# A change to a kernel

A Trainium2 kernel in raw Bass. Each change is traced through the code before it is run; then its result is given, and at the end why.

## The inputs

The reference program's inputs, by name, type and shape:

~~~text
L0_attn_x: float32 [8, 256, 128]
L0_attn_ln_g: float32 [128]
L0_attn_ln_b: float32 [128]
L0_attn_w1_w: float32 [128, 128]
L0_attn_w1_b: float32 [128]
L0_attn_v1_w: float32 [128, 128]
L0_attn_v1_b: float32 [128]
L0_attn_w2_w: float32 [128, 128]
L0_attn_w2_b: float32 [128]
L0_attn_conv_w: float32 [128, 1, 3]
L0_attn_A_log: float32 [128, 16]
L0_attn_D_skip: float32 [128]
L0_attn_W_dt: float32 [128, 128]
L0_attn_b_dt: float32 [128]
L0_attn_W_B: float32 [128, 16]
L0_attn_W_C: float32 [128, 16]
L0_ffn_Wqkv: float32 [6, 128, 3072]
L0_ffn_q_scale: float32 [6, 64]
L0_ffn_k_scale: float32 [6, 64]
L0_ffn_Wo: float32 [6, 1024, 128]
L0_ffn_ln_g: float32 [6, 128]
L0_ffn_ln_b: float32 [6, 128]
L0_ffn_W1: float32 [6, 128, 682]
L0_ffn_b1: float32 [6, 682]
L0_ffn_W2: float32 [6, 341, 128]
L0_ffn_b2: float32 [6, 128]
~~~

## The kernel

This version passes the check below. Parts that the changes do not touch are left out, as marked.

~~~python
from contextlib import ExitStack
import numpy as np
import concourse.bass as bass
from concourse import mybir
F32 = mybir.dt.float32
BF16 = mybir.dt.bfloat16
F32R = mybir.dt.float32r
ALU = mybir.AluOpType
ACT = mybir.ActivationFunctionType
AX = mybir.AxisListType
P = 128
BATCH, SEQ = 8, 256
HEADS, DH = 16, 64
PAIRS = HEADS // 2
WIN = 32
NWIN = SEQ // WIN
CHUNK_SEQS = 2
COLS = CHUNK_SEQS * SEQ
CHUNKS = BATCH // CHUNK_SEQS
TOKENS = BATCH * SEQ
DEPTH = 6
INNER = HEADS * DH
HIDDEN = int(P * 4 * 2 / 3)
HIDDEN_CUTS = [(a, min(P, HIDDEN - a)) for a in range(0, HIDDEN, P)]
STATES = 16
QK_SCALE = 8.0
EPS = 1e-5
SUBSTEPS = PAIRS
RING = 12
SCORES_LAG = SUBSTEPS + 2
PROBS_LAG = SCORES_LAG + 1
VALUES_LAG = SCORES_LAG + 2
V_LAG = 5
GROUPS = HEADS // 4
ITEM_WINS = CHUNK_SEQS * NWIN
NORM_ROWS = 2 * GROUPS
C_IDENT, C_CENTER, C_MEAN, C_SUMSEL = 0, P, 2 * P, 2 * P + 1
C_TABLES = C_SUMSEL + 64
C_STAY = C_TABLES + 4 * SEQ
C_MASK = C_STAY
C_SPREAD = C_MASK + NWIN * 2 * WIN
C_END = C_SPREAD + GROUPS * P
HEAD_ORDER = [32 * f + 16 * q + r for q in range(2) for f in range(2) for r in range(16)]
PARTNER = [(i + 16) % 32 for i in range(32)]
V_QS, V_QSR, V_KS, V_KSR, V_G, V_B, V_B2, V_BA, V_BG, V_END = 0, 1, 2, 3, 4, 5, 6, 7, 10, 13
M_G, M_B, M_W1B, M_V1B, M_W2B, M_D, M_BDT, M_CONV, M_ALOG, M_END = 0, 1, 2, 3, 4, 5, 6, 7, 10, 26
def norm_row(p, which):
    return 32 * (2 * (p % 2) + which) + 2 * (p // 2)
class Signal:
    def __init__(self, sem):
        self.sem, self.count = sem, 0
    def next(self, by=1):
        self.count += by
        return (self.sem, self.count)
class Queue:
    def __init__(self):
        self.ops, self.seen = [], {}
    def __call__(self, make, after=(), signal=None, by=1):
        for event in after:
# ... lines 60 to 62 left out
            if self.seen.get(sem, 0) < value:
                self.seen[sem] = value
                self.ops.append(lambda e, s=sem, v=value: e.wait_ge(s, v))
        if make is None:
            return None
# ... lines 68 to 70 left out
        event = signal.next(by)
        self.ops.append(lambda e: make(e).then_inc(signal.sem, by))
        return event
    def run(self, e):
        for op in self.ops:
            op(e)
def macaron_kernel(nc, x_in, consts_in, vec_in, mvec_in, wqkv_in, wo_in, w1_in, w2_in,
                   mw_in, wb_in, out):
    ctx = ExitStack()
    with ctx:
        def sb(name, shape, dt=F32):
            return ctx.enter_context(nc.sbuf_tensor(name, shape, dt))
        def bank(name):
            return ctx.enter_context(nc.psum_tensor(name, [P, COLS], F32))
        def sig(name):
            return Signal(ctx.enter_context(nc.semaphore(name)))
        consts = sb("consts", [P, C_STAY])
        ident = consts[:, C_IDENT:C_IDENT + P]
# ... lines 89 to 98 left out
        wqk_hi = sb("wqk_hi", [P, PAIRS, 2 * P], F32R)
        wqk_lo = sb("wqk_lo", [P, PAIRS, 2 * P], F32R)
# ... lines 101 to 107 left out
        qk_ring = [sb("q_ring", [P, RING, COLS]), sb("k_ring", [P, RING, COLS])]
        v_buf = sb("v_buf", [P, 2, 2 * NWIN, 4 * DH])
# ... lines 110 to 125 left out
        base_dram = nc.dram_tensor("base_dram", [P, TOKENS], F32).ap()
        proj = [bank("proj_q"), bank("proj_k")]
        scores = bank("scores")
        attp = [bank("attp0"), bank("attp1")]
        sums = bank("sums")
# ... lines 131 to 133 left out
        def S(name):
            if name not in by_name:
                by_name[name] = sig(name)
            return by_name[name]
        def barrier():
            for q in (pe, dve, act, pool, sp):
                q(None, [(s.sem, s.count) for s in by_name.values() if s.count])
        gen_state = {"n": 0, "read": [None, None]}
        def take_bank():
            i = gen_state["n"] % 2
            gen_state["n"] += 1
            return i, general[i], gen_state["read"][i]
        def bank_read(i, event):
            gen_state["read"][i] = event
        ev_const = sp(lambda e: e.dma_start(consts[:, :], consts_in[:, 0:C_STAY]), signal=S("consts_loaded"), by=16)
# ... lines 149 to 161 left out
        ev = None
# ... lines 163 to 172 left out
        last = {"centered_read": None, "rstd_read": None, "var_t_read": None}
        def norm_center(src, ready):
            i, g, free = take_bank()
            ev = pe(lambda e: e.matmul(g[:, :], center, src, start=True, stop=True),
                    [free, ready], signal=S("ln_centered"))
            ev = dve(lambda e: e.tensor_copy(centered[:, :], g[:, :]),
                     [ev, last["centered_read"]], signal=S("ln_center_kept"))
            bank_read(i, ev)
            return pool(lambda e: e.tensor_tensor(rstd[:, :], centered[:, :], centered[:, :], ALU.mult),
                        [ev, last["rstd_read"]], signal=S("ln_squared"))
        def norm_var(squared):
            i, g, free = take_bank()
            ev = pe(lambda e: e.matmul(g[:, :], mean, rstd[:, :], start=True, stop=True),
                    [free, squared], signal=S("ln_var"))
            ev = dve(lambda e: e.tensor_scalar(rstd[:, :], g[:, :], EPS, None, ALU.add),
                     [ev], signal=S("ln_var_kept"))
            bank_read(i, ev)
            ev = dve(lambda e: e.transpose(var_t.rearrange("p w k -> p (w k)"), rstd[:, :]),
                     [ev, last["var_t_read"]], signal=S("ln_var_turned"))
            return dve(lambda e: e.reciprocal(var_t[:, :, 0:1], var_t[:, :, 0:1]), [ev], signal=S("ln_inv"))
        def norm_root(inv):
            ev = act(lambda e: e.activation(var_t[:, :, 0:1], var_t[:, :, 0:1], ACT.Sqrt), [inv],
                     signal=S("ln_rstd"))
            ev = dve(lambda e: e.transpose(rstd[:, :], var_t[:, :, 0:1].broadcast_to([P, ITEM_WINS, WIN])),
                     [ev], signal=S("ln_rstd_turned"))
            last["var_t_read"] = ev
            return ev
        def norm_apply(ev, dst, gain=None, bias=None, dst_free=()):
            to = dst if gain is None else centered[:, :]
            ev = pool(lambda e: e.tensor_tensor(to, centered[:, :], rstd[:, :], ALU.mult),
                      [ev, *dst_free], signal=S("ln_scaled"))
            last["rstd_read"] = last["centered_read"] = ev
            if gain is not None:
                ev = pool(lambda e: e.tensor_scalar(dst, centered[:, :], gain, bias, ALU.mult, ALU.add),
                          [ev], signal=S("ln_affine"))
                last["centered_read"] = ev
            return ev
        xs_read = [None] * CHUNKS
        def shift_tokens(c, ready, x_wait=None):
            src = x[:, c * COLS:(c + 1) * COLS].rearrange("p (s t) -> p s t", s=CHUNK_SEQS)
            dst = xs[:, c * CHUNK_SEQS:(c + 1) * CHUNK_SEQS, :]
            act(lambda e: e.activation(dst[0:64, :, :], src[0:64, :, :], ACT.Copy),
                [ready, xs_read[c], ev_zero])
            return act(lambda e: e.activation(dst[64:P, :, 1:SEQ], src[64:P, :, 0:SEQ - 1], ACT.Copy),
                       signal=S("shifted_tokens"))
# ... lines 218 to 230 left out
        def stack(xs_ready):
# ... lines 232 to 245 left out
            def load_tables(layer):
                for which in range(2):
                    w_ready["sin", layer, which] = pool(
                        lambda e, which=which: e.tensor_scalar(sin_scaled[:, which, :], tables[:, 2 * which + 1, :],
                        vcol(layer, V_QSR + 2 * which), None, ALU.mult),
                        [slot_free["sin"][which], ev_vec, ev_const], signal=S("sin_scaled"))
            def load_v(layer):
                i = vround["n"] % 2
                vround["n"] += 1
                w_ready["wv", layer] = (i, sp(lambda e: e.dma_start(wv[:, i, :], wqkv_in[layer][:, 2 * INNER:]),
                                              [slot_free["wv"][i]], signal=S(f"wv{i}_loaded"), by=16))
            def load_wo(layer):
                src = wo_in[layer].rearrange("(p d) n -> d p n", d=P)
                w_ready["wo", layer] = sp(lambda e: e.dma_start(wo[:, :, :], src), [slot_free["wo"]],
                                          signal=S("wo_loaded"), by=16)
            def load_w1(layer):
                w_ready["w1", layer] = sp(lambda e: e.dma_start(w1[:, :], w1_in[layer]), [slot_free["w1"]],
                                          signal=S("w1_loaded"), by=16)
            def load_w2(layer):
                full = len(HIDDEN_CUTS) - 1
                src = w2_in[layer][0:full * P, :].rearrange("(j d) n -> d j n", d=P)
                sp(lambda e: e.dma_start(w2[:, 0:full, :], src), [slot_free["w2"]],
                   signal=S("w2_loaded"), by=16)
                a, n = HIDDEN_CUTS[-1]
                w_ready["w2", layer] = sp(lambda e: e.dma_start(w2[0:n, full, :], w2_in[layer][a:a + n, :]),
                                          signal=S("w2_loaded"), by=16)
            def vcol(layer, i):
                return vec[:, layer * V_END + i:layer * V_END + i + 1]
            def split_tokens(n):
                c, r = items[n][1], n % 2
                src = xs[:, c * CHUNK_SEQS:(c + 1) * CHUNK_SEQS, :].rearrange("p s t -> p (s t)")
                ev = act(lambda e: e.activation(xs_hi[:, r, :], src, ACT.Copy), [x_state[c], misc["xs_parts"][r]],
                         signal=S("xs_hi_made"))
                state[n]["xs"] = dve(lambda e: e.tensor_tensor(xs_lo[:, r, :], src, xs_hi[:, r, :].bitcast(F32),
                                     ALU.subtract), [ev], signal=S("xs_lo_made"))
# ... lines 281 to 294 left out
                def by_seq(a):
                    return a.rearrange("p (s t) -> p s t", s=CHUNK_SEQS)
                def both(a):
                    return a.unsqueeze(1).broadcast_to([P, CHUNK_SEQS, SEQ])
# ... lines 299 to 313 left out
            def sum_squares(n, couple):
                for j in range(4):
                    p, which = 2 * couple + j // 2, j % 2
                    sel = consts[:, C_SUMSEL + 30 - 2 * couple:C_SUMSEL + 62 - 2 * couple]
                    wait = [state[n]["sq", p, which]]
                    if couple == 0:
                        wait += [misc["sums_read"], ev_const]
                    ev = pe(lambda e, j=j, sel=sel: e.matmul(sums[32 * j:32 * j + 32, :], sel,
                            squares[:, j, :], start=(couple == 0), stop=(couple == PAIRS // 2 - 1)),
                            wait, signal=S("squares_summed") if j == 3 else None)
                misc["squares"] = [ev] * 4
                state[n]["sums"] = ev
            def invert_norms(n):
                ev = dve(lambda e: e.tensor_scalar(inv_norm[:, :], sums[:, :], 1e-24, None, ALU.max),
                         [state[n]["sums"], misc["inv_read"]], signal=S("sums_kept"))
                misc["sums_read"] = ev
                ev = dve(lambda e: e.transpose(norm_t.rearrange("p w h -> p (w h)"), inv_norm[:, :]),
                         [ev, misc["norm_t_read"]], signal=S("sums_turned"))
                used = norm_t[:, :, 0:NORM_ROWS]
                ev = dve(lambda e: e.reciprocal(used, used), [ev], signal=S("sums_inverted"))
                state[n]["inverted"] = ev
# ... lines 335 to 346 left out
            def turn_k_norms(n):
                ev = dve(lambda e: e.transpose(inv_norm[:, :], norm_t.rearrange("p w h -> p (w h)")),
                         [state[n]["k_root"]], signal=S("k_norms_turned"))
                misc["norm_t_read"] = state[n]["k_turned"] = ev
            def split_k_norms(n):
                ev = state[n]["k_turned"]
                ev = act(lambda e: e.activation(inv_hi[:, :], inv_norm[:, :], ACT.Copy),
                                         [ev, misc["inv_parts_read"]], signal=S("inv_hi_made"))
                state[n]["inv"] = misc["inv_read"] = dve(
                    lambda e: e.tensor_tensor(inv_lo[:, :], inv_norm[:, :], inv_hi[:, :].bitcast(F32), ALU.subtract),
                    [ev], signal=S("inv_lo_made"))
# ... lines 358 to 410 left out
            def spread_keys(y):
                return y.unsqueeze(2).broadcast_to([P, NWIN, 2 * WIN])
# ... lines 413 to 436 left out
            def attend_exp(n, s):
                y = probs[:, s % 2, :]
                state[n]["exp", s] = act(lambda e: e.activation(y, y, ACT.Exp), [state[n]["scaled", s]],
                                         signal=S("exponent"))
            def attend_probs(n, s):
                b = s % 2
                def cube(y):
                    return y.rearrange("p (w k) -> p w k", w=NWIN)
                ev = dve(lambda e: e.tensor_reduce(row_sum[:, b, :], cube(probs[:, b, :]), AX.X, ALU.add),
                         [state[n]["exp", s]], signal=S("row_sum"))
                ev = dve(lambda e: e.reciprocal(row_sum[:, b, :], row_sum[:, b, :]), [ev], signal=S("row_inv"))
                state[n]["p", s] = pool(lambda e: e.tensor_tensor(cube(probs[:, b, :]), cube(probs[:, b, :]),
                                        spread_keys(row_sum[:, b, :]), ALU.mult), [ev], signal=S("probs_done"))
            def attend_turn(n, s):
                b = s % 2
                ev = dve(lambda e: e.transpose(probs_t[:, b, :], probs[:, b, :]),
                         [state[n]["p", s], misc["probs_t_read"][b]], signal=S("probs_turned"))
                misc["probs_read"][b] = ev
                state[n]["pt", s] = ev
            def attend_values(n, s, blocks, done):
                group, seq = s // CHUNK_SEQS, s % CHUNK_SEQS
                b = s % 2
                for kb in blocks:
                    width = 2 * WIN if kb < NWIN - 1 else WIN
                    for h in range(4):
# ... lines 462 to 465 left out
                        ev = pe(lambda e, o=o, lhs=lhs, rhs=rhs, kb=kb: e.matmul(o, lhs, rhs, start=(kb == 0),
                                stop=True, skip_group_check=True),
                                [state[n]["pt", s], state[n]["v", (seq + 1) * NWIN // 2 - 1], *misc["attp"]],
                                signal=S("valued") if end else None)
                if not done:
                    return
                misc["probs_t_read"][b] = ev
                v_read[n % 2] = ev
                for j in range(2):
                    to = att[:, 2 * group + j, seq * SEQ:(seq + 1) * SEQ]
                    k = act(lambda e, j=j, to=to: e.activation(to, attp[j][:, 0:SEQ], ACT.Copy),
                            [ev, att_read[2 * group + j]], signal=S("att_kept"))
                    misc["attp"][j] = k
                state[n]["att"] = k
            def project_out(n, pairs):
                layer, c = items[n]
                i, g, free = take_bank()
                for p in pairs:
                    ev = pe(lambda e, p=p: e.matmul(g[:, :], wo[:, p, :], att[:, p, :], start=(p == pairs[0]),
                                                    stop=(p == pairs[-1])),
                            [free, w_ready["wo", layer], state[n]["att"]],
                            signal=S("out_projected") if p == pairs[-1] else None)
                for p in pairs:
                    att_read[p] = ev
                slot_free["wo"] = ev
                xc = x[:, c * COLS:(c + 1) * COLS]
                ev = dve(lambda e: e.tensor_tensor(xc, xc, g[:, :], ALU.add), [ev, x_state[c]],
                         signal=S("att_added"))
                bank_read(i, ev)
                if pairs[-1] < PAIRS - 1:
                    x_state[c] = ev
                    return
                x_state[c] = shift_tokens(c, ev)
                if c == CHUNKS - 1 and layer + 1 < DEPTH:
                    load_wo(layer + 1)
            def ffn_center(n):
                c = items[n][1]
                rhs = xs[:, c * CHUNK_SEQS:(c + 1) * CHUNK_SEQS, :]
                state[n]["lnsq"] = norm_center(rhs, x_state[c])
                xs_read[c] = (S("ln_centered").sem, S("ln_centered").count)
            def ffn_var(n):
                state[n]["lninv"] = norm_var(state[n]["lnsq"])
            def ffn_root(n):
                state[n]["lnroot"] = norm_root(state[n]["lninv"])
            def ffn_norm(n):
                layer = items[n][0]
                state[n]["xn"] = norm_apply(state[n]["lnroot"], centered[:, :], vcol(layer, V_G), vcol(layer, V_B))
            def ffn_gate(n, j):
                layer = items[n][0]
                a, m = HIDDEN_CUTS[j]
                i, g, free = take_bank()
                ev = pe(lambda e: e.matmul(g[0:m, :], w1[:, HIDDEN + a:HIDDEN + a + m], centered[:, :],
                        start=True, stop=True), [free, w_ready["w1", layer], state[n]["xn"]], signal=S("gate_done"))
                ev = act(lambda e: e.activation(hidden[0:m, j, :], g[0:m, :], ACT.Gelu,
                         bias=vcol(layer, V_BG + j)[0:m, :]), [ev, misc["hidden_read"]], signal=S("gelu_done"))
                bank_read(i, ev)
                state[n]["gate", j] = ev
            def ffn_value(n, j):
                layer = items[n][0]
                a, m = HIDDEN_CUTS[j]
                i, g, free = take_bank()
                ev = pe(lambda e: e.matmul(g[0:m, :], w1[:, a:a + m], centered[:, :], start=True, stop=True),
                        [free], signal=S("value_done"))
                last["centered_read"] = slot_free["w1"] = ev
                ev = dve(lambda e: e.scalar_tensor_tensor(out=hidden[0:m, j, :], in0=g[0:m, :],
                         scalar=vcol(layer, V_BA + j)[0:m, :], in1=hidden[0:m, j, :], op0=ALU.add, op1=ALU.mult),
                         [ev, state[n]["gate", j]], signal=S("hidden_done"))
                bank_read(i, ev)
                state[n]["hidden"] = ev
                if j == len(HIDDEN_CUTS) - 1 and items[n][1] == CHUNKS - 1 and layer + 1 < DEPTH:
                    load_w1(layer + 1)
            def ffn_out(n):
                layer, c = items[n]
                i, g, free = take_bank()
                for j, (a, m) in enumerate(HIDDEN_CUTS):
                    ev = pe(lambda e, j=j, m=m: e.matmul(g[:, :], w2[0:m, j, :], hidden[0:m, j, :],
                            start=(j == 0), stop=(j == len(HIDDEN_CUTS) - 1)),
                            [free, w_ready["w2", layer], state[n]["hidden"]],
                            signal=S("ffn_done") if j == len(HIDDEN_CUTS) - 1 else None)
                misc["hidden_read"] = slot_free["w2"] = ev
                xc = x[:, c * COLS:(c + 1) * COLS]
                ev = dve(lambda e: e.scalar_tensor_tensor(out=xc, in0=g[:, :], scalar=vcol(layer, V_B2), in1=xc,
                         op0=ALU.add, op1=ALU.add), [ev, x_state[c]], signal=S("ffn_added"))
                bank_read(i, ev)
                x_state[c] = shift_tokens(c, ev)
                if c == CHUNKS - 1 and layer + 1 < DEPTH:
                    load_w2(layer + 1)
            load_v(0)
# ... lines 554 to 559 left out
            N = len(items)
# ... lines 561 to 565 left out
            after_k = {-3: [lambda n: project_out(n, (0, 1))], -1: [lambda n: project_out(n, (2, 3))]}
            end = {6: [ffn_var]}
            def stage_c(t, pieces):
                for k, stages in pieces.items():
                    n = (t - k) // SUBSTEPS - 2
                    if (t - k) % SUBSTEPS == 0 and 0 <= n < N:
                        for stage in stages:
                            stage(n)
            def at(t, lag):
                n, p = divmod(t - lag, SUBSTEPS)
                return (n, p) if 0 <= n < N else None
            for t in range(SUBSTEPS * (N + 3) + 6):
                n, p = divmod(t, SUBSTEPS)
                now = at(t, 0)
                if p == 0 and now and n and items[n][1] == 0:
                    load_tables(items[n][0])
                stage_c(t, early)
                norms_due = p == 1 and 0 <= n - 1 < N
                if norms_due:
                    invert_norms(n - 1)
                if scores_at := at(t, SCORES_LAG):
                    attend_scores(*scores_at)
                if p % 2 == 0:
                    m, couple = (n, p // 2 - 1) if p else (n - 1, PAIRS // 2 - 1)
                    if 0 <= m < N and couple >= 0:
                        sum_squares(m, couple)
                if now:
# ... lines 593 to 595 left out
                    project(n, p, 0)
                if scores_at and p % 2 == 0:
                    spread_k_norms(scores_at[0], scores_at[1] // 2)
                if v_at := at(t, V_LAG):
# ... lines 600 to 610 left out
                if values_at := at(t, VALUES_LAG):
                    attend_values(*values_at, range(0, NWIN // 2), False)
                stage_c(t, middle)
                stage_c(t, late)
                if values_at:
                    attend_values(*values_at, range(NWIN // 2, NWIN), True)
                if norms_due:
                    split_k_norms(n - 1)
# ... lines 619 to 623 left out
                if scores_at:
                    attend_exp(*scores_at)
                stage_c(t, end)
                if now:
                    layer, c = items[n]
                    if c == CHUNKS - 1 and layer + 1 < DEPTH:
                        load_pair(layer + 1, p)
                        if p == 0:
                            load_v(layer + 1)
                if now and n < N - 1 and p == SUBSTEPS - 2:
                    state[n + 1] = {}
                    split_tokens(n + 1)
            return x_state
        def layer_norm(c, ready, dst, gain=None, bias=None):
            sq = norm_center(x[:, c * COLS:(c + 1) * COLS], ready)
            return norm_apply(norm_root(norm_var(sq)), dst, gain, bias)
        def half_step(ready, load_first):
            stored = [sp(lambda e, c=c: e.dma_start(base_dram[:, c * COLS:(c + 1) * COLS],
                      x[:, c * COLS:(c + 1) * COLS]), [ready[c]], signal=S("base_stored"), by=16)
                      for c in range(CHUNKS)]
            xs_ready = []
            for c in range(CHUNKS):
                ev = layer_norm(c, ready[c], x[:, c * COLS:(c + 1) * COLS]) if False else None
                sq = norm_center(x[:, c * COLS:(c + 1) * COLS], ready[c])
                ev = norm_apply(norm_root(norm_var(sq)), x[:, c * COLS:(c + 1) * COLS], dst_free=[stored[-1]])
                xs_ready.append(shift_tokens(c, ev))
            ends = stack(xs_ready)
            done = []
            for c in range(CHUNKS):
                base = qk_ring[0][:, c, :]
                ev = sp(lambda e, c=c, base=base: e.dma_start(base, base_dram[:, c * COLS:(c + 1) * COLS]),
                        [stored[-1], *ring_read[0]], signal=S(f"base{c}_loaded"), by=16)
                xc = x[:, c * COLS:(c + 1) * COLS]
                done.append(dve(lambda e, xc=xc, base=base: e.scalar_tensor_tensor(out=xc, in0=xc, scalar=0.5,
                            in1=base, op0=ALU.mult, op1=ALU.add), [ev, ends[c]], signal=S("half_added")))
                for w in (0, 1):
                    ring_read[w] = [done[-1]] * RING
            return done
        def scan_block():
            barrier()
            pool_a = [qk_ring[0][:, i, :] for i in range(RING)]
            pool_b = [qk_ring[1][:, i, :] for i in range(RING)]
            xn, u, z, dt, dtu, acc, e1, ln1, gate, corr = pool_a[:10]
            decay = [pool_b[0], pool_b[1]]
            drive = [pool_b[2], pool_b[3]]
            hstate = [pool_b[4], pool_b[5]]
            hc = [pool_b[6], pool_b[7]]
            padded = v_buf[:, 0, 0:3, :].rearrange("p w c -> p (w c)")[:, 0:CHUNK_SEQS * (SEQ + 2)]\
                .rearrange("p (s t) -> p s t", s=CHUNK_SEQS)
            mw = v_buf[:, 1, 0:2, :].rearrange("p w c -> p (w c)")[:, 0:4 * P].rearrange("p (m n) -> p m n", m=4)
            wbc = v_buf[:, 1, 2, 0:2 * STATES]
            mvec = v_buf[:, 1, 3, 0:M_END]
            neg_a = v_buf[:, 1, 4, 0:STATES]
            def mcol(i):
                return mvec[:, i:i + 1]
            sp(lambda e: e.dma_start(mw, mw_in.rearrange("m d n -> d m n")), signal=S("m_loaded"), by=16)
            sp(lambda e: e.dma_start(wbc, wb_in), signal=S("m_loaded"), by=16)
            ev_m = sp(lambda e: e.dma_start(mvec, mvec_in), signal=S("m_loaded"), by=16)
            act(lambda e: e.activation(neg_a, mvec[:, M_ALOG:M_ALOG + STATES], ACT.Exp), [ev_m],
                signal=S("m_a"))
            ev_a = act(lambda e: e.mul(neg_a, neg_a, -1.0), [(S("m_a").sem, S("m_a").count)], signal=S("m_a"))
            ev_pad = pool(lambda e: e.memset(padded, 0.0), signal=S("m_pad"))
            acc_read = dtu_read = None
            rd = {"drive": [None, None], "hc": [None, None], "h": [None, None], "decay": [None, None]}
            done = []
            chain = S("m_dve")
            def D(make, after=()):
                return dve(make, [*after, (chain.sem, chain.count)] if chain.count else after, signal=chain)
            for c in range(CHUNKS):
                xc = x[:, c * COLS:(c + 1) * COLS]
                prev = done[-1] if done else None
                ev = layer_norm(c, prev, xn)
                sq = norm_center(xn, ev)
                ev = norm_apply(norm_root(norm_var(sq)), xn, mcol(M_G), mcol(M_B))
                def linear(m, rhs, ready):
                    i, g, free = take_bank()
                    return i, g, pe(lambda e: e.matmul(g[:, :], mw[:, m, :], rhs, start=True, stop=True),
                                    [free, ready, ev_m], signal=S("m_linear"))
                ev_xn = ev
                i, g, ev = linear(0, xn, ev_xn)
                g3 = g[:, :].rearrange("p (s t) -> p s t", s=CHUNK_SEQS)
                ev = D(lambda e, g3=g3: e.tensor_scalar(padded[:, :, 1:SEQ + 1], g3, mcol(M_W1B), None, ALU.add),
                       [ev, ev_pad])
                bank_read(i, ev)
                u3 = u.rearrange("p (s t) -> p s t", s=CHUNK_SEQS)
                D(lambda e: e.tensor_scalar(u3, padded[:, :, 0:SEQ], mcol(M_CONV), None, ALU.mult), [ev_m])
                D(lambda e: e.scalar_tensor_tensor(out=u3, in0=padded[:, :, 1:SEQ + 1], scalar=mcol(M_CONV + 1),
                  in1=u3, op0=ALU.mult, op1=ALU.add))
                ev = D(lambda e: e.scalar_tensor_tensor(out=u3, in0=padded[:, :, 2:SEQ + 2], scalar=mcol(M_CONV + 2),
                       in1=u3, op0=ALU.mult, op1=ALU.add))
                ev_u = act(lambda e: e.activation(u, u, ACT.Silu), [ev], signal=S("m_u"))
                i, g, ev = linear(1, xn, ev_xn)
                ev_gate = act(lambda e, g=g: e.activation(gate, g[:, :], ACT.Silu, bias=mcol(M_V1B)), [ev],
                              signal=S("m_gate"))
                bank_read(i, ev_gate)
                i, g, ev = linear(2, u, ev_u)
                ev = D(lambda e, g=g: e.tensor_scalar(z, g[:, :], mcol(M_BDT), None, ALU.add), [ev])
                bank_read(i, ev)
                ev = D(lambda e: e.scalar_tensor_tensor(out=e1, in0=z, scalar=-1.0, in1=z, op0=ALU.mult, op1=ALU.min))
                ev = act(lambda e: e.activation(e1, e1, ACT.Exp), [ev], signal=S("m_exp"))
                ev_w = D(lambda e: e.tensor_scalar(corr, e1, 1.0, None, ALU.add), [ev])
                ev_l = act(lambda e: e.activation(ln1, corr, ACT.Ln), [ev_w], signal=S("m_ln"))
                D(lambda e: e.scalar_tensor_tensor(out=corr, in0=corr, scalar=1.0, in1=e1, op0=ALU.subtract,
                  op1=ALU.subtract), [ev_l])
                D(lambda e: e.tensor_tensor(ln1, ln1, corr, ALU.subtract))
                ev_dt = D(lambda e: e.scalar_tensor_tensor(out=dt, in0=z, scalar=0.0, in1=ln1, op0=ALU.max,
                          op1=ALU.add))
                ev_dtu = D(lambda e: e.tensor_tensor(dtu, dt, u, ALU.mult), [ev_u])
                ev_acc = pool(lambda e: e.tensor_scalar(acc, u, mcol(M_D), None, ALU.mult), [ev_u, acc_read],
                              signal=S("m_acc"))
                for s in range(STATES):
                    b = s % 2
                    ev_dec = act(lambda e, s=s, b=b: e.activation(decay[b], dt, ACT.Exp, scale=neg_a[:, s:s + 1]),
                                 [ev_dt, ev_a, rd["decay"][b]], signal=S("m_decay"))
                    i, g, free = take_bank()
                    ev = pe(lambda e, s=s, g=g: e.matmul(g[:, :], wbc[:, s:s + 1].broadcast_to([P, P]), u,
                            start=True, stop=True), [free, ev_u, ev_m], signal=S("m_b"))
                    ev = dve(lambda e, b=b, g=g: e.tensor_tensor(drive[b], dtu, g[:, :], ALU.mult),
                             [ev, ev_dtu, rd["drive"][b]], signal=S("m_drive"))
                    bank_read(i, ev)
                    for q in range(CHUNK_SEQS):
                        cut = slice(q * SEQ, (q + 1) * SEQ)
                        ev_h = dve(lambda e, b=b, cut=cut: e.tensor_tensor_scan(hstate[b][:, cut], decay[b][:, cut],
                                   drive[b][:, cut], 0.0, ALU.mult, ALU.add), [ev, ev_dec, rd["h"][b]],
                                   signal=S("m_scan"))
                    rd["decay"][b] = rd["drive"][b] = ev_h
                    i, g, free = take_bank()
                    ev = pe(lambda e, s=s, g=g: e.matmul(g[:, :], wbc[:, STATES + s:STATES + s + 1].broadcast_to([P, P]),
                            u, start=True, stop=True), [free], signal=S("m_c"))
                    ev = dve(lambda e, b=b, g=g: e.tensor_tensor(hc[b], hstate[b], g[:, :], ALU.mult),
                             [ev, ev_h, rd["hc"][b]], signal=S("m_hc"))
                    rd["h"][b] = ev
                    bank_read(i, ev)
                    ev_acc = pool(lambda e, b=b: e.tensor_tensor(acc, acc, hc[b], ALU.add), [ev, ev_acc],
                                  signal=S("m_acc"))
                    rd["hc"][b] = ev_acc
                ev = D(lambda e: e.tensor_tensor(acc, acc, gate, ALU.mult), [ev_acc, ev_gate])
                i, g, ev = linear(3, acc, ev)
                acc_read = ev
                ev = D(lambda e, g=g, xc=xc: e.scalar_tensor_tensor(out=xc, in0=g[:, :], scalar=mcol(M_W2B), in1=xc,
                       op0=ALU.add, op1=ALU.add), [ev])
                bank_read(i, ev)
                done.append(ev)
            barrier()
            return done
        ready = half_step(x_ready, True)
        ready = scan_block()
        ready = half_step(ready, False)
        barrier()
        out_tiles = out.rearrange("b (h p) d -> p (b h) d", p=P)
        stage_out = qk_ring[1][:, 0:4, :].rearrange("p r (h d) -> p (r h) d", d=P)
        for c in range(CHUNKS):
            i, g, free = take_bank()
            for j in range(4):
                ev = pe(lambda e, c=c, j=j, g=g: e.transpose(g[:, j * P:(j + 1) * P],
                        x[:, (4 * c + j) * P:(4 * c + j + 1) * P], ident), [free, ready[c]],
                        signal=S("out_turned") if j == 3 else None)
            ev = dve(lambda e, c=c, g=g: e.tensor_copy(stage_out[:, 4 * c:4 * c + 4, :],
                     g[:, :].rearrange("p (h d) -> p h d", d=P)), [ev], signal=S("out_kept"))
            bank_read(i, ev)
            ev_out = sp(lambda e, c=c: e.dma_start(out_tiles[:, 4 * c:4 * c + 4, :], stage_out[:, 4 * c:4 * c + 4, :]),
                        [ev], signal=S("out_stored"), by=16)
        sp(None, [ev_out])
        block = ctx.enter_context(nc.Block())
        @block.sync
        def _(e):
            sp.run(e)
        @block.tensor
        def _(e):
            pe.run(e)
        @block.vector
        def _(e):
            dve.run(e)
        @block.scalar
        def _(e):
            act.run(e)
        @block.gpsimd
        def _(e):
            pool.run(e)
def constants():
    f = np.float32
    c = np.zeros((P, C_END), f)
    c[:, C_IDENT:C_IDENT + P] = np.eye(P, dtype=f)
    c[:, C_CENTER:C_CENTER + P] = np.eye(P, dtype=f) - f(1 / P)
    c[:, C_MEAN] = f(1 / P)
    c[np.arange(P), C_SUMSEL + 30 + np.arange(P) // DH] = 1
    half = np.arange(0, DH, 2, dtype=f)
    inv_freq = (f(1) / f(10000) ** (half / f(DH))).astype(f)
    t = np.arange(SEQ, dtype=f)
    freqs = t[:, None] * inv_freq[None, :]
    freqs = np.concatenate([freqs, freqs], -1)
    base = ((half + f(0.4 * DH)) / f(1.4 * DH)).astype(f)
    power = ((t - SEQ // 2) / f(WIN // 2)).astype(f)
    scale = base[None, :] ** power[:, None]
    scale = np.concatenate([scale, scale], -1).astype(f)
    inv = (f(1) / scale).astype(f)
    sign = np.where(np.arange(DH) < DH // 2, f(-1), f(1))
    tables = [np.cos(freqs) * scale, np.sin(freqs) * scale * sign, np.cos(freqs) * inv, np.sin(freqs) * inv * sign]
    for i, y in enumerate(tables):
        c[:, C_TABLES + i * SEQ:C_TABLES + (i + 1) * SEQ] = np.tile(y.T[HEAD_ORDER].astype(f), (2, 1))
    i = np.arange(P)[:, None, None] % WIN
    w = np.arange(NWIN)[None, :, None]
    j = np.arange(2 * WIN)[None, None, :]
    seen = np.where(j < WIN, (j >= i) & (w > 0), j - WIN <= i)
    c[:, C_MASK:C_SPREAD] = np.where(seen, f(0), f(-1e30)).reshape(P, -1)
    for head in range(HEADS):
        c[norm_row(head // 2, 1) + head % 2, C_SPREAD + head * WIN:C_SPREAD + (head + 1) * WIN] = 1
    return c
def kernel(**inputs):
    import concourse.bacc as bacc
    from concourse.bass_utils import run_bass_kernel_spmd
    a = {k: np.ascontiguousarray(v) for k, v in inputs.items()}
    vec = np.zeros((P, DEPTH, V_END), np.float32)
    for at, name in ((V_QS, "q_scale"), (V_KS, "k_scale")):
        s = a["L0_ffn_" + name]
        swapped = np.concatenate([s[:, DH // 2:], s[:, :DH // 2]], 1)
        vec[:, :, at] = np.concatenate([s[:, HEAD_ORDER]] * 2, 1).T
        vec[:, :, at + 1] = np.concatenate([swapped[:, HEAD_ORDER]] * 2, 1).T
    vec[:, :, V_G], vec[:, :, V_B], vec[:, :, V_B2] = a["L0_ffn_ln_g"].T, a["L0_ffn_ln_b"].T, a["L0_ffn_b2"].T
    for j, (s, n) in enumerate(HIDDEN_CUTS):
        vec[:n, :, V_BA + j] = a["L0_ffn_b1"][:, s:s + n].T
        vec[:n, :, V_BG + j] = a["L0_ffn_b1"][:, HIDDEN + s:HIDDEN + s + n].T
    m = "L0_attn_"
    mvec = np.concatenate([np.stack([a[m + k] for k in ("ln_g", "ln_b", "w1_b", "v1_b", "w2_b", "D_skip", "b_dt")], 1),
                           a[m + "conv_w"][:, 0, :], a[m + "A_log"]], 1)
    wqkv = a["L0_ffn_Wqkv"].reshape(DEPTH, P, 3, HEADS, DH)
    wqkv = np.concatenate([wqkv[:, :, 0:2][..., HEAD_ORDER], wqkv[:, :, 2:3]], 2).reshape(DEPTH, P, 3 * INNER)
    arrays = {
        "x": a[m + "x"], "consts": constants(), "vec": vec.reshape(P, -1), "mvec": np.ascontiguousarray(mvec),
        "wqkv": wqkv, "wo": a["L0_ffn_Wo"], "w1": a["L0_ffn_W1"], "w2": a["L0_ffn_W2"],
        "mw": np.stack([a[m + k] for k in ("w1_w", "v1_w", "W_dt", "w2_w")]),
        "wb": np.ascontiguousarray(np.concatenate([a[m + "W_B"], a[m + "W_C"]], 1)),
    }
    nc = bacc.Bacc("TRN2", target_bir_lowering=False, num_devices=1)
    args = [nc.dram_tensor(f"in_{k}", v.shape, mybir.dt.from_np(v.dtype), kind="ExternalInput").ap() for k, v in arrays.items()]
    out = nc.dram_tensor("out", a[m + "x"].shape, F32, kind="ExternalOutput").ap()
    macaron_kernel(nc, *args, out)
    r = run_bass_kernel_spmd(nc, [{f"in_{k}": v for k, v in arrays.items()}], core_ids=[0])
    return r.results[0]["out"]
~~~

## The check

Each version is built for the chip and then run in the instruction-level simulator with its race detector on. The run must end, and the outputs must be finite and agree with the reference within bounds. A version can fail by a data race, a semaphore race, a deadlock, NaN or inf, wrong values, a read of memory that it has not written, or a refusal by the build. The simulator fills memory that was never written with NaN and refuses most reads of bytes that still belong to an earlier tile.

## Change 1, to the kernel above

~~~diff
--- before.py
+++ after.py
@@ -661,17 +661,18 @@
             return done
         def scan_block():
             barrier()
-            pool_a = [qk_ring[0][:, i, :] for i in range(RING)]
-            pool_b = [qk_ring[1][:, i, :] for i in range(RING)]
-            xn, u, z, dt, dtu, acc, e1, ln1, gate, corr = pool_a[:10]
-            decay = [pool_b[0], pool_b[1]]
-            drive = [pool_b[2], pool_b[3]]
-            hstate = [pool_b[4], pool_b[5]]
-            hc = [pool_b[6], pool_b[7]]
+            tiles = [qk_ring[k][:, i, :] for k in (0, 1) for i in range(RING)]
+            xn, z, e1, ln1, corr, y = tiles[0:6]
+            u, dt, dtu, gate = tiles[6:8], tiles[8:10], tiles[10:12], tiles[12:14]
+            decay, drive, hstate, hc, c_kept = (tiles[14 + 2 * k:16 + 2 * k] for k in range(5))
+            bc_hi = [wqk_hi[:, k:k + 2, :].rearrange("p a c -> p (a c)") for k in (1, 3)]
+            bc_lo = [wqk_lo[:, k:k + 2, :].rearrange("p a c -> p (a c)") for k in (1, 3)]
+            row_sel = wqk_hi[:, 0, 0:2 * STATES]
+            b_bank, c_bank, acc_bank = proj, attp, [scores, sums]
             padded = v_buf[:, 0, 0:3, :].rearrange("p w c -> p (w c)")[:, 0:CHUNK_SEQS * (SEQ + 2)]\
                 .rearrange("p (s t) -> p s t", s=CHUNK_SEQS)
-            mw = v_buf[:, 1, 0:2, :].rearrange("p w c -> p (w c)")[:, 0:4 * P].rearrange("p (m n) -> p m n", m=4)
-            wbc = v_buf[:, 1, 2, 0:2 * STATES]
+            mw = v_buf[:, 1, 0:2, :].rearrange("p w c -> p (w c)").rearrange("p (m n) -> p m n", m=4)
+            wbc = v_buf[:, 1, 2, 0:P]
             mvec = v_buf[:, 1, 3, 0:M_END]
             neg_a = v_buf[:, 1, 4, 0:STATES]
             def mcol(i):
@@ -679,91 +680,149 @@
             sp(lambda e: e.dma_start(mw, mw_in.rearrange("m d n -> d m n")), signal=S("m_loaded"), by=16)
             sp(lambda e: e.dma_start(wbc, wb_in), signal=S("m_loaded"), by=16)
             ev_m = sp(lambda e: e.dma_start(mvec, mvec_in), signal=S("m_loaded"), by=16)
-            act(lambda e: e.activation(neg_a, mvec[:, M_ALOG:M_ALOG + STATES], ACT.Exp), [ev_m],
-                signal=S("m_a"))
-            ev_a = act(lambda e: e.mul(neg_a, neg_a, -1.0), [(S("m_a").sem, S("m_a").count)], signal=S("m_a"))
+            ev = act(lambda e: e.activation(neg_a, mvec[:, M_ALOG:M_ALOG + STATES], ACT.Exp), [ev_m],
+                     signal=S("m_a"))
+            ev_a = act(lambda e: e.mul(neg_a, neg_a, -1.0), [ev], signal=S("m_a"))
             ev_pad = pool(lambda e: e.memset(padded, 0.0), signal=S("m_pad"))
-            acc_read = dtu_read = None
-            rd = {"drive": [None, None], "hc": [None, None], "h": [None, None], "decay": [None, None]}
-            done = []
+            ev_sel = dve(lambda e: e.tensor_copy(row_sel, ident[:, 0:2 * STATES]), signal=S("m_sel"))
+            rd = {k: [None, None] for k in ("decay", "drive", "h", "hc", "c_kept", "b_bank", "c_bank", "acc", "u",
+                                            "dt", "dtu", "gate", "bc")}
+            rd["xn"] = None
+            made = {}
+            done = [None] * CHUNKS
             chain = S("m_dve")
             def D(make, after=()):
                 return dve(make, [*after, (chain.sem, chain.count)] if chain.count else after, signal=chain)
-            for c in range(CHUNKS):
+            def linear(m, rhs, waits):
+                i, g, free = take_bank()
+                return i, g, pe(lambda e: e.matmul(g[:, :], mw[:, m, :], rhs, start=True, stop=True),
+                                [free, ev_m, *waits], signal=S("m_linear"))
+            def prepare(c):
+                k = c % 2
                 xc = x[:, c * COLS:(c + 1) * COLS]
-                prev = done[-1] if done else None
-                ev = layer_norm(c, prev, xn)
-                sq = norm_center(xn, ev)
-                ev = norm_apply(norm_root(norm_var(sq)), xn, mcol(M_G), mcol(M_B))
-                def linear(m, rhs, ready):
-                    i, g, free = take_bank()
-                    return i, g, pe(lambda e: e.matmul(g[:, :], mw[:, m, :], rhs, start=True, stop=True),
-                                    [free, ready, ev_m], signal=S("m_linear"))
+                ev = rd["xn"]
+                for gain, bias in ((None, None), (mcol(M_G), mcol(M_B))):
+                    sq = norm_center(xc if gain is None else xn, ev)
+                    yield
+                    var = norm_var(sq)
+                    yield
+                    ev = norm_apply(norm_root(var), xn, gain, bias, dst_free=[rd["xn"]])
+                    yield
                 ev_xn = ev
-                i, g, ev = linear(0, xn, ev_xn)
+                i, g, ev = linear(0, xn, [ev_xn])
                 g3 = g[:, :].rearrange("p (s t) -> p s t", s=CHUNK_SEQS)
-                ev = D(lambda e, g3=g3: e.tensor_scalar(padded[:, :, 1:SEQ + 1], g3, mcol(M_W1B), None, ALU.add),
+                yield
+                ev = D(lambda e: e.tensor_scalar(padded[:, :, 1:SEQ + 1], g3, mcol(M_W1B), None, ALU.add),
                        [ev, ev_pad])
                 bank_read(i, ev)
-                u3 = u.rearrange("p (s t) -> p s t", s=CHUNK_SEQS)
-                D(lambda e: e.tensor_scalar(u3, padded[:, :, 0:SEQ], mcol(M_CONV), None, ALU.mult), [ev_m])
+                i, g, ev = linear(1, xn, [ev_xn])
+                rd["xn"] = ev
+                ev_gate = act(lambda e, g=g: e.activation(gate[k], g[:, :], ACT.Silu, bias=mcol(M_V1B)),
+                              [ev, rd["gate"][k]], signal=S("m_gate"))
+                bank_read(i, ev_gate)
+                yield
+                u3 = u[k].rearrange("p (s t) -> p s t", s=CHUNK_SEQS)
+                D(lambda e: e.tensor_scalar(u3, padded[:, :, 0:SEQ], mcol(M_CONV), None, ALU.mult),
+                  [ev_m, rd["u"][k]])
                 D(lambda e: e.scalar_tensor_tensor(out=u3, in0=padded[:, :, 1:SEQ + 1], scalar=mcol(M_CONV + 1),
                   in1=u3, op0=ALU.mult, op1=ALU.add))
                 ev = D(lambda e: e.scalar_tensor_tensor(out=u3, in0=padded[:, :, 2:SEQ + 2], scalar=mcol(M_CONV + 2),
                        in1=u3, op0=ALU.mult, op1=ALU.add))
-                ev_u = act(lambda e: e.activation(u, u, ACT.Silu), [ev], signal=S("m_u"))
-                i, g, ev = linear(1, xn, ev_xn)
-                ev_gate = act(lambda e, g=g: e.activation(gate, g[:, :], ACT.Silu, bias=mcol(M_V1B)), [ev],
-                              signal=S("m_gate"))
-                bank_read(i, ev_gate)
-                i, g, ev = linear(2, u, ev_u)
-                ev = D(lambda e, g=g: e.tensor_scalar(z, g[:, :], mcol(M_BDT), None, ALU.add), [ev])
-                bank_read(i, ev)
-                ev = D(lambda e: e.scalar_tensor_tensor(out=e1, in0=z, scalar=-1.0, in1=z, op0=ALU.mult, op1=ALU.min))
-                ev = act(lambda e: e.activation(e1, e1, ACT.Exp), [ev], signal=S("m_exp"))
-                ev_w = D(lambda e: e.tensor_scalar(corr, e1, 1.0, None, ALU.add), [ev])
-                ev_l = act(lambda e: e.activation(ln1, corr, ACT.Ln), [ev_w], signal=S("m_ln"))
+                ev_u = act(lambda e: e.activation(u[k], u[k], ACT.Silu), [ev], signal=S("m_u"))
+                yield
+                i, g, ev_z = linear(2, u[k], [ev_u])
+                j, g2, free = take_bank()
+                ev = pe(lambda e: e.matmul(g2[:, :], wbc, u[k], start=True, stop=True), [free], signal=S("m_bc"))
+                yield
+                ev_z = D(lambda e, g=g: e.tensor_scalar(z, g[:, :], mcol(M_BDT), None, ALU.add), [ev_z])
+                bank_read(i, ev_z)
+                ev_e = D(lambda e: e.scalar_tensor_tensor(out=e1, in0=z, scalar=-1.0, in1=z, op0=ALU.mult,
+                         op1=ALU.min))
+                ev_e = act(lambda e: e.activation(e1, e1, ACT.Exp), [ev_e], signal=S("m_exp"))
+                ev = act(lambda e: e.activation(bc_hi[k], g2[:, :], ACT.Copy), [ev, rd["bc"][k]],
+                         signal=S("m_bc_hi"))
+                yield
+                ev = D(lambda e: e.tensor_tensor(bc_lo[k], g2[:, :], bc_hi[k].bitcast(F32), ALU.subtract), [ev])
+                bank_read(j, ev)
+                made["bc", c] = ev
+                ev = D(lambda e: e.tensor_scalar(corr, e1, 1.0, None, ALU.add), [ev_e])
+                ev = act(lambda e: e.activation(ln1, corr, ACT.Ln), [ev], signal=S("m_ln"))
+                yield
                 D(lambda e: e.scalar_tensor_tensor(out=corr, in0=corr, scalar=1.0, in1=e1, op0=ALU.subtract,
-                  op1=ALU.subtract), [ev_l])
+                  op1=ALU.subtract), [ev])
                 D(lambda e: e.tensor_tensor(ln1, ln1, corr, ALU.subtract))
-                ev_dt = D(lambda e: e.scalar_tensor_tensor(out=dt, in0=z, scalar=0.0, in1=ln1, op0=ALU.max,
-                          op1=ALU.add))
-                ev_dtu = D(lambda e: e.tensor_tensor(dtu, dt, u, ALU.mult), [ev_u])
-                ev_acc = pool(lambda e: e.tensor_scalar(acc, u, mcol(M_D), None, ALU.mult), [ev_u, acc_read],
-                              signal=S("m_acc"))
+                yield
+                made["dt", c] = D(lambda e: e.scalar_tensor_tensor(out=dt[k], in0=z, scalar=0.0, in1=ln1,
+                                  op0=ALU.max, op1=ALU.add), [rd["dt"][k]])
+                made["dtu", c] = D(lambda e: e.tensor_tensor(dtu[k], dt[k], u[k], ALU.mult), [rd["dtu"][k]])
+                made["gate", c] = ev_gate
+            def finish(c):
+                k = c % 2
+                xc = x[:, c * COLS:(c + 1) * COLS]
+                yield
+                yield
+                ev = D(lambda e: e.scalar_tensor_tensor(out=y, in0=u[k], scalar=mcol(M_D), in1=acc_bank[k][:, :],
+                       op0=ALU.mult, op1=ALU.add), [made["acc", c], rd["y"] if "y" in rd else None])
+                rd["acc"][k] = rd["u"][k] = ev
+                ev = D(lambda e: e.tensor_tensor(y, y, gate[k], ALU.mult), [made["gate", c]])
+                rd["gate"][k] = ev
+                i, g, ev = linear(3, y, [ev])
+                rd["y"] = ev
+                yield
+                done[c] = D(lambda e: e.scalar_tensor_tensor(out=xc, in0=g[:, :], scalar=mcol(M_W2B), in1=xc,
+                            op0=ALU.add, op1=ALU.add), [ev])
+                bank_read(i, done[c])
+            def spread_row(g, row, k, waits, signal):
+                sel = row_sel[:, row:row + 1].broadcast_to([P, P])
+                pe(lambda e: e.matmul(g[:, :], sel, bc_lo[k], start=True, stop=False), [ev_sel, *waits])
+                return pe(lambda e: e.matmul(g[:, :], sel, bc_hi[k], start=False, stop=True), signal=signal)
+            for step in prepare(0):
+                pass
+            for c in range(CHUNKS):
+                k = c % 2
+                beside = []
+                if c:
+                    beside.append(finish(c - 1))
+                if c + 1 < CHUNKS:
+                    beside.append(prepare(c + 1))
+                def add_state(s):
+                    b = s % 2
+                    rd["hc"][b] = made["acc", c] = pe(
+                        lambda e, k=k: e.matmul(acc_bank[k][:, :], ident, hc[b], start=(s == 0), stop=(s == STATES - 1)),
+                        [made["hc", s], rd["acc"][k]], signal=S("m_acc"))
                 for s in range(STATES):
                     b = s % 2
-                    ev_dec = act(lambda e, s=s, b=b: e.activation(decay[b], dt, ACT.Exp, scale=neg_a[:, s:s + 1]),
-                                 [ev_dt, ev_a, rd["decay"][b]], signal=S("m_decay"))
-                    i, g, free = take_bank()
-                    ev = pe(lambda e, s=s, g=g: e.matmul(g[:, :], wbc[:, s:s + 1].broadcast_to([P, P]), u,
-                            start=True, stop=True), [free, ev_u, ev_m], signal=S("m_b"))
-                    ev = dve(lambda e, b=b, g=g: e.tensor_tensor(drive[b], dtu, g[:, :], ALU.mult),
-                             [ev, ev_dtu, rd["drive"][b]], signal=S("m_drive"))
-                    bank_read(i, ev)
+                    ev_b = spread_row(b_bank[b], s, k, [made["bc", c], rd["b_bank"][b]], S("m_b"))
+                    ev_c = spread_row(c_bank[b], STATES + s, k, [rd["c_bank"][b]], S("m_c"))
+                    rd["bc"][k] = ev_c
+                    ev_dec = act(lambda e, s=s, b=b, k=k: e.activation(decay[b], dt[k], ACT.Exp, scale=neg_a[:, s:s + 1]),
+                                 [made["dt", c], ev_a, rd["decay"][b]], signal=S("m_decay"))
+                    rd["dt"][k] = ev_dec
+                    ev = dve(lambda e, b=b, k=k: e.tensor_tensor(drive[b], dtu[k], b_bank[b][:, :], ALU.mult),
+                             [ev_b, made["dtu", c], rd["drive"][b]], signal=S("m_drive"))
+                    rd["b_bank"][b] = rd["dtu"][k] = ev
                     for q in range(CHUNK_SEQS):
                         cut = slice(q * SEQ, (q + 1) * SEQ)
                         ev_h = dve(lambda e, b=b, cut=cut: e.tensor_tensor_scan(hstate[b][:, cut], decay[b][:, cut],
                                    drive[b][:, cut], 0.0, ALU.mult, ALU.add), [ev, ev_dec, rd["h"][b]],
                                    signal=S("m_scan"))
                     rd["decay"][b] = rd["drive"][b] = ev_h
-                    i, g, free = take_bank()
-                    ev = pe(lambda e, s=s, g=g: e.matmul(g[:, :], wbc[:, STATES + s:STATES + s + 1].broadcast_to([P, P]),
-                            u, start=True, stop=True), [free], signal=S("m_c"))
-                    ev = dve(lambda e, b=b, g=g: e.tensor_tensor(hc[b], hstate[b], g[:, :], ALU.mult),
-                             [ev, ev_h, rd["hc"][b]], signal=S("m_hc"))
-                    rd["h"][b] = ev
-                    bank_read(i, ev)
-                    ev_acc = pool(lambda e, b=b: e.tensor_tensor(acc, acc, hc[b], ALU.add), [ev, ev_acc],
-                                  signal=S("m_acc"))
-                    rd["hc"][b] = ev_acc
-                ev = D(lambda e: e.tensor_tensor(acc, acc, gate, ALU.mult), [ev_acc, ev_gate])
-                i, g, ev = linear(3, acc, ev)
-                acc_read = ev
-                ev = D(lambda e, g=g, xc=xc: e.scalar_tensor_tensor(out=xc, in0=g[:, :], scalar=mcol(M_W2B), in1=xc,
-                       op0=ALU.add, op1=ALU.add), [ev])
-                bank_read(i, ev)
-                done.append(ev)
+                    ev = act(lambda e, b=b: e.activation(c_kept[b], c_bank[b][:, :], ACT.Copy),
+                             [ev_c, rd["c_kept"][b]], signal=S("m_c_kept"))
+                    rd["c_bank"][b] = ev
+                    ev = pool(lambda e, b=b: e.tensor_tensor(hc[b], hstate[b], c_kept[b], ALU.mult),
+                              [ev, ev_h, rd["hc"][b]], signal=S("m_hc"))
+                    rd["h"][b] = rd["c_kept"][b] = made["hc", s] = ev
+                    if s:
+                        add_state(s - 1)
+                    if beside and next(beside[0], "end") == "end":
+                        beside.pop(0)
+                add_state(STATES - 1)
+                for rest in beside:
+                    for step in rest:
+                        pass
+            for step in finish(CHUNKS - 1):
+                pass
             barrier()
             return done
         ready = half_step(x_ready, True)
@@ -852,7 +911,7 @@
         "x": a[m + "x"], "consts": constants(), "vec": vec.reshape(P, -1), "mvec": np.ascontiguousarray(mvec),
         "wqkv": wqkv, "wo": a["L0_ffn_Wo"], "w1": a["L0_ffn_W1"], "w2": a["L0_ffn_W2"],
         "mw": np.stack([a[m + k] for k in ("w1_w", "v1_w", "W_dt", "w2_w")]),
-        "wb": np.ascontiguousarray(np.concatenate([a[m + "W_B"], a[m + "W_C"]], 1)),
+        "wb": np.ascontiguousarray(np.concatenate([a[m + "W_B"], a[m + "W_C"]] * (P // (2 * STATES)), 1)),
     }
     nc = bacc.Bacc("TRN2", target_bir_lowering=False, num_devices=1)
     args = [nc.dram_tensor(f"in_{k}", v.shape, mybir.dt.from_np(v.dtype), kind="ExternalInput").ap() for k, v in arrays.items()]
~~~

### Trace

1. Hunks in order.
   - Tile table: 24 tiles come from `qk_ring[0..1][:, 0..11, :]`. Names `u, dt, dtu, gate` become pairs, and `c_kept` and `y` are new. `bc_hi`, `bc_lo` and `row_sel` lie in `wqk_hi` and `wqk_lo`. `proj`, `attp` and `[scores, sums]` become scan banks. `wbc` is now 128 columns wide.
   - Setup: `row_sel` is filled on signal `m_sel`; `rd`, `made` and `done` are reshaped.
   - `prepare(c)` is a generator holding two norms, conv, gate, softplus and the B/C projection (`m_bc`, `m_bc_hi`).
   - `finish(c)` is a generator holding D-skip, gate, last linear and residual.
   - Scan loop: `spread_row`, the `c_kept` copy, the Pool product `m_hc`, PE accumulation `m_acc`, and interleaving through `beside`.
   - Host: `wb` is repeated four times.

2. Tile count and shapes. Slices 0:6, 6:8, 8:10, 10:12 and 12:14 are followed by `14 + 2k` for k=0..4, which ends at 24 = 2*12. No tile is shared. `wqk_hi[:, 1:3, :]` and `[:, 3:5, :]` give 2*256 = 512 columns, and `row_sel` sits in index 0, disjoint. `mw` takes 2*256 = 512 = 4*128 columns. `wbc` takes 128 of the 256 columns of window 2. Host `wb` is (16+16)*4 = 128 columns, matching the DMA.

3. Does `row_sel` pick the right row? It holds identity columns 0..31. With stationary `row_sel[:, row]` broadcast, every output partition equals row `row` of the moving operand. `wbc.T @ u` puts B_s in row s and C_s in row 16+s, and `STATES + s` matches. Rows 32..127 are filled by the repeated columns, so zero times NaN never occurs. The lo and hi parts are summed in one group, `start=True, stop=False` then `start=False, stop=True`, and the selector 1.0 is exact. The values hold to about fp32 accuracy.

4. Operand legality. Both matmul operands in `spread_row` are F32R, written by DVE or ACT with F32R output. `bc_lo` follows the form of `xs_lo`. The stride-zero stationary was used in F32 before; for F32R the Trainium skill does not say whether a rule differs, and this stays a small residual. Pool reads `hstate` and `c_kept`, both SBUF; the PSUM read of C is on ACT. The first instruction of `finish` has one PSUM input, `acc_bank[k]`, and an SBUF `u[k]`. The rest is ordinary.

5. PSUM. There are eight banks: proj 2, attp 2, scores, sums, general 2. The acc bank runs `start=(s == 0)` through `stop=(s == STATES - 1)` with no other matmul in it. The Trainium skill says a first matmul clears bits only in its own bank, so the interleaved B and C groups do not disturb it. Chunk 0 uses scores, chunk 1 sums, and chunk 2 scores again, waiting on `rd["acc"][0]`, which `finish(0)` set during chunk 1.

6. Generator schedule. At c=0 only `prepare(1)` runs. It has 6 yields in the norms and 7 more, 13 in all, so call 14 (s=13) ends it. At c=1 `finish(0)` yields at s=0 and 1, runs its body at s=2, and ends at s=3. `prepare(2)` starts at s=4 and takes 12 calls up to s=15; the tail loop `for rest in beside` finishes it. c=3 has only `finish(2)`, and `finish(3)` runs after the loop. Every `made[..., c+1]` therefore exists before chunk c+1 starts.

7. Can two takers hold a general bank with a stale `free`? Only `beside[0]` advances, and the scan itself takes no general bank. In `prepare`, `linear(2)` takes one bank and `g2` the other. `bank_read(i, ev_z)` and `bank_read(j, ev)` both come before the next take. `finish` takes one bank, reads it, and ends before `prepare` starts. ACT reads `g2` for `bc_hi`, then DVE reads it waiting on that event, so there is no collision. This closes with `bank_read(j, ev)`.

8. Late-bound lambdas. Queued operations run after the whole trace. `g3` and `g2` are assigned once per generator, the rebound `g` is passed as `g=g`, and `k` is a generator local. `linear` and `spread_row` have their own scopes. In `add_state(s)`, `b` and `s` are call locals and `k=k` is bound at creation. Scan lambdas bind `s`, `b` and `k`. Nothing reads a later value.

9. Scan slots, s=0,1,2,15. `hc[b]` is written by Pool waiting on `rd["hc"][b]`. At s=2 that is the event of `add_state(0)`, issued at s=1. At the next chunk's s=0 it is `add_state(14)`, and at s=1 `add_state(15)`. `hstate[b]` waits on `rd["h"][b]`, Pool's read two states back. `decay[b]` waits on the second scan cut. `c_kept[b]` waits on the Pool read. `b_bank` and `c_bank` wait on the DVE and ACT reads. `made["hc", s]` for s-1 is still this chunk's value when `add_state(s - 1)` reads it.

10. Pairs across chunks. Does `prepare(2)` overwrite k=0 while something of chunk 0 still reads it?
   - `u[0]` waits on `rd["u"][0]` from `finish(0)`; the older PE reads reached DVE through z and `bc_lo`.
   - `gate[0]` waits on `rd["gate"][0]`.
   - `bc_hi[0]` waits on `rd["bc"][0]`, the last `m_c` matmul, and `bc_lo` follows it through ACT. The skill states that matmuls complete in program order, so the unsignalled lo matmuls are covered.
   - `dt[0]` waits on the last decay, and `dtu[0]` on the last drive.

   These close for k=1 alike.

11. Single buffers. `xn` is written with `dst_free=[rd["xn"]]`, the `linear(1)` event, after `linear(0)` on the same PE. The affine rewrite follows the second centering's PE read through DVE and Pool. `z`, `e1`, `corr`, `ln1` and `padded` are ordered by `chain` plus the ACT events. `y` waits on `rd["y"]`, the linear(3) read. `x` chunk c is written long after its centering read.

12. Removed waits. `dtu` lost `[ev_u]`, but `linear(2)` waits for `ev_u` and the z D waits for that matmul. The `m_bc` matmul has only `[free]`; `linear(2)` directly before it waited for `ev_u`, and `ev_m` is 48 = all three DMAs. Does Pool read `mcol(M_G)` before its DMA? ACT waited on `ev_m` before `neg_a`, and every `norm_root` passes through ACT afterwards.

13. Who else holds `wqk_hi`, the PSUM banks and the ring? `barrier()` at both ends waits on every signal's count on all five queues.

14. Semaphores. `m_acc` is now incremented only by PE, `m_hc` only by Pool, and each new name by one engine. Four names are added. Every wait names an event already issued in trace order, so that order is a valid execution and no cycle exists.

15. Forecast. No fault was found. The riskiest new access is the rewrite of `bc_hi[k]` during the neighbouring chunk, closed by `[ev, rd["bc"][k]]`. The residual doubt is a builder rule for the broadcast F32R stationary. The version should pass.

Verdict before the run: it passes the check (chance of passing: 88 in 100).

### Result

The version passed the check.

## Why change 1 passed

A near version produced NaN or inf:

~~~text
NonfiniteError: dt.float32@q_ring_set+4608:[[6144, 128], [1, 512]]_acted has 1642 nonfinite elements, 2.5054931640625%
~~~

From that version to this one:

~~~diff
--- before.py
+++ after.py
@@ -786,9 +786,8 @@
                 if c + 1 < CHUNKS:
                     beside.append(prepare(c + 1))
-                summed = []
                 def add_state(s):
                     b = s % 2
                     rd["hc"][b] = made["acc", c] = pe(
-                        lambda e: e.matmul(acc_bank[k][:, :], ident, hc[b], start=(s == 0), stop=(s == STATES - 1)),
+                        lambda e, k=k: e.matmul(acc_bank[k][:, :], ident, hc[b], start=(s == 0), stop=(s == STATES - 1)),
                         [made["hc", s], rd["acc"][k]], signal=S("m_acc"))
                 for s in range(STATES):
@@ -797,8 +796,8 @@
                     ev_c = spread_row(c_bank[b], STATES + s, k, [rd["c_bank"][b]], S("m_c"))
                     rd["bc"][k] = ev_c
-                    ev_dec = act(lambda e, s=s, b=b: e.activation(decay[b], dt[k], ACT.Exp, scale=neg_a[:, s:s + 1]),
+                    ev_dec = act(lambda e, s=s, b=b, k=k: e.activation(decay[b], dt[k], ACT.Exp, scale=neg_a[:, s:s + 1]),
                                  [made["dt", c], ev_a, rd["decay"][b]], signal=S("m_decay"))
                     rd["dt"][k] = ev_dec
-                    ev = dve(lambda e, b=b: e.tensor_tensor(drive[b], dtu[k], b_bank[b][:, :], ALU.mult),
+                    ev = dve(lambda e, b=b, k=k: e.tensor_tensor(drive[b], dtu[k], b_bank[b][:, :], ALU.mult),
                              [ev_b, made["dtu", c], rd["drive"][b]], signal=S("m_drive"))
                     rd["b_bank"][b] = rd["dtu"][k] = ev
~~~

The easiest break is a closure over the loop's `k`. The queues only collect lambdas; `block` runs them after the chunk loop, when `scan_block`'s `k` is 3 % 2 = 1. A bare `k` would therefore name buffer 1 in every chunk, while the waits were computed at trace time for the right one. The passing lines `lambda e, s=s, b=b, k=k:` for the decay, `b=b, k=k` for the drive and `lambda e, k=k:` in `add_state` fix the value when each operation is queued. `prepare` and `finish` use `k` freely because each generator owns its copy.

The near version lacks all three bindings. Its message names `q_ring` at element 4608 = 9*512, which is slot 9. `dt` is `tiles[8:10]`, so slot 9 is `dt[1]`, read by an activation. Chunk 0 should read `dt[0]`, since `prepare(0)` filled slot 8. Likely the first decay met leftover q data there, and Exp with a negative scale overflowed on negative entries; the message gives neither chunk nor cause. The same slip would misdirect `dtu[k]` and `acc_bank[k]`; not run separately.

The deciding rule is Python's late binding together with the deferred `Queue`, and it comes from the code.

The trace in hindsight. The forecast was right. Step 8 decided it: it noted that queued operations run after the whole trace and that "Scan lambdas bind `s`, `b` and `k`", with `k=k` in `add_state`. The recounts hold: 24 tiles, 13 yields in `prepare`, 12 calls for `prepare(2)` from s=4 to s=15, four new signal names and 48 for `ev_m`. Step 5's eight banks rest partly on the unprinted allocation of `general`. Step 13 leaves `load_pair` and most of the opening loads unseen. Step 4's doubt about the broadcast F32R stationary is settled for the build and the simulator only; a chip was not run.

To carry over. When a change makes buffers alternate by chunk in a kernel that queues lambdas for later, check every lambda for a loop variable it reads unbound. Waits computed at trace time may be right while the operand index is the last chunk's.
